# A change to a kernel

A Trainium2 kernel in raw Bass. Each change is traced through the code before it is run; then its result is given, and at the end why.

## The kernel

This version passes the check below. Parts that the changes do not touch are left out, as marked.

~~~python
from contextlib import ExitStack
import concourse.bass as bass
from concourse import mybir
F32 = mybir.dt.float32
BF16 = mybir.dt.bfloat16
U32 = mybir.dt.uint32
I32 = mybir.dt.int32
ALU = mybir.AluOpType
ACT = mybir.ActivationFunctionType
AX = mybir.AxisListType.X
P = 128
B, SEQ, D = 8, 256, 256
TILES = B * SEQ // P
SPARE = 4
KC = D // P
CTX = 77
H, HD, PAD = 16, 16, 32
HC = H // 4
VW = HD + 1
# ... lines 20 to 25 left out
TOPK = 32
NH1 = 64
LN_EPS = 1e-5
BIG = 3.0e38
PACKS = {
# ... lines 31 to 45 left out
ROWS = {
# ... lines 47 to 69 left out
def Bag(**things):
    return type("Bag", (), things)
def places(fields):
    at, out = 0, {}
    for name, n in fields:
        out[name] = (at, n)
        at += n
# ... lines 77 to 89 stand in the diff
    def lanes(self, name, n):
# ... lines 91 to 96 left out
    def __init__(self, pool, stage, trips, lanes, ahead=(), **per):
        self.stage, self.trips, self.lanes, self.per = stage, trips, lanes, per
        at = {n: pool.called(stage, n) for n in per}
        self.sems = {n: pool.lanes(at[n], lanes) for n in per}
        self.before = [(sem, value) for n in ("done", "zT") if n in pool.sems
                       for sem, value in zip(pool.sems[n], pool.raised[n]) if value]
# ... lines 103 to 107 left out
    def up(self, name, lane=0):
        return self.sems[name][lane], 1
    def at(self, name, lane, trip, n):
        k = self.per[name]
        assert n <= k, (self.stage, name, n, k)
        return self.sems[name][lane], trip * k + (self.base[name][lane] + n)
class Chain:
    def __init__(self, eng, sig, lane, trip, name="dve_step"):
        self.eng, self.sig, self.lane, self.trip, self.name, self.n = eng, sig, lane, trip, name, 0
# ... lines 117 to 122 left out
def cut(ap, **sizes):
# ... lines 124 to 126 left out
    def __init__(self, tensor, size, at=0):
        self.tensor, self.size, self.at = tensor, size, at
    def take(self, *shape, dt=None):
        n = 1
        for s in shape:
            n *= s
        words = n if dt is None else (n + 1) // 2
        ap = self.tensor[:, self.at:self.at + words]
        self.at += words
        assert self.at <= self.size, (self.at, self.size)
        if dt is not None:
            ap = ap.bitcast(dt)
        if len(shape) == 2:
            ap = ap.rearrange("p (a b) -> p a b", a=shape[0])
        if len(shape) == 3:
            ap = ap.rearrange("p (a b c) -> p a b c", a=shape[0], b=shape[1])
        return ap
def enter(k, eng, sig):
    for sem, value in sig.before:
        eng.wait_ge(sem, value)
    sem, value = k.loaded[sig.stage]
    if value:
        eng.wait_ge(sem, value)
def hold(k, eng, name):
    eng.sem_inc(k.held[name], 1)
# ... lines 152 to 157 left out
def w_of(k, stage, name, rows=None):
    at, n = k.pack[stage][name]
    ap = k.slot[stage][:, at:at + n]
    return ap if rows is None else ap.rearrange("p (r n) -> p r n", r=rows)
def row_of(k, stage, name):
    at, n = k.rows[stage][name]
    return k.rowslot[stage][0:1, at:at + n]
def spread_of(k, stage, name):
    at, n = k.spread[stage][name]
    return k.slot[stage][:, at:at + n]
def col_of(k, name, c=0, parts=P):
    at, _ = k.colpos[name]
    return k.cols[0:parts, at + c:at + c + 1]
def scalar_of(k, name, parts=P):
# ... lines 172 to 174 left out
    at, n = k.maskpos[name]
    return k.masks[:, at:at + n]
RSQRT_STEPS = 10
# ... lines 178 to 181 left out
    for _ in range(3):
# ... lines 183 to 188 left out
        ins = v.bn_stats(st[:, 6 * t:6 * t + 6], src[:, t, :])
# ... lines 190 to 192 left out
        ins = v.bn_aggr(st[:, 12 + 2 * t:14 + 2 * t], st[:, 6 * t:6 * t + 6])
# ... lines 194 to 197 left out
        ins = v.tensor_scalar(dst[:, t, :], src[:, t, :], st[:, 12 + 2 * t:13 + 2 * t], st[:, 18 + t:19 + t],
                              ALU.subtract, ALU.mult)
    return ins
def norms_plan(k, stage, split=0):
    earlier = STAGES[STAGES.index(stage) - 1]
    fresh = 0 if earlier in k.stats_ready else {"L0_attn": TILES, "L3_attn": 2}.get(stage, 4)
    return Bag(sig=Signals(k.signals, stage, 1, 1, dve_step=2 + (fresh > 0) + RSQRT_STEPS,
                           **({"n_step": 2 + RSQRT_STEPS} if split else {})),
               fresh=fresh, ready=k.stats_ready.get(earlier), split=split)
def stats_vector(k, dve, sig, lane, trip, lanes=2):
# ... lines 208 to 218 left out
        ins = v.bn_stats(of(t), k.xs[:, SPARE + t, :])
# ... lines 220 to 225 left out
        ins = v.bn_aggr(k.norm[:, t, :], of(t))
# ... lines 227 to 230 left out
def norms_part_vector(k, dve, s, part):
    v = k.nc.vector
    first, last = (0, s.split) if part == 0 else (s.split, TILES)
    ch = Chain(dve, s.sig, 0, 0, "n_step" if part else "dve_step")
    sem, value = s.ready
    dve.wait_ge(sem, value - (TILES - last) // 2)
    hold(k, dve, "vector")
    for t in range(first, last):
        ins = v.bn_aggr(k.norm[:, t, :], k.stats[:, 6 * (SPARE + t):6 * (SPARE + t + 1)])
    ch.link(ins)
    var = k.var[:, first:last]
    ch.link(v.tensor_scalar(var, k.norm[:, first:last, 1:2].rearrange("p t o -> p (t o)"), LN_EPS, None, ALU.add))
    rsqrt(k, ch.link, k.rstd[:, first:last], var, k.newton[:, first:last])
    ch.close()
# ... lines 245 to 248 left out
        ins = k.nc.vector.tensor_scalar(dst[:, t, :], x[:, t, :], norm[:, t, 0:1], rstd[:, t:t + 1], ALU.subtract,
                                        ALU.mult)
# ... lines 251 to 264 left out
        ins = k.nc.tensor.matmul(out, lhsT, rhs, start=start and i == 0, stop=i == n - 1)
    if row is not None:
        ins = k.nc.tensor.matmul(out, k.ones[0:1, 0:out.shape[0]], row, start=False, stop=True)
    return ins
def proj_feature(k, out, w, src, cols, n):
    return products(k, out, [(w[:, c, cols:cols + n], src[:, c, :]) for c in range(KC)])
def proj_token(k, out, src, t, w, row=None, kc=KC):
    return products(k, out, [(src[:, c, t:t + P], w[:, c, :]) for c in range(kc)], row)
def zT_tensor(k, pe, sig, trip, bufs, at=1):
# ... lines 274 to 276 left out
def zT_scalar(k, act, sig, trip, bufs, at=1):
    for lane, buf in enumerate(bufs):
        act.wait_ge(*sig.at("zT_ps", lane, trip, 1))
        k.nc.scalar.activation(buf.zT.rearrange("p c t -> p (c t)"), bank(k, lane, at), ACT.Copy)\
            .then_inc(*sig.up("zT", lane))
def lane_buffers(k, lanes=2):
    c = Carve(k.arena, k.arena_size)
    bufs = []
    for _ in range(lanes):
        bufs.append(Bag(z=c.take(2, D), zT=c.take(KC, SEQ), st=c.take(22)))
# ... lines 287 to 292 stand in the diff
               vw=PAD if wide else VW, scale=1.0 / 16.0 if wide else 0.25)
def step(a, n, at):
    return Bag(a=a, n=n, at=at % 2)
def narrow_signals(a):
    per = dict(kv_ps=1, kv=1, q_ps=1, q=1, s_ps=a.rounds, top=a.rounds, part=4, mT_ps=1, mT=1, t_ps=a.rounds,
               prob=a.rounds, o_ps=2, raw=2, back_ps=1, rec=1, o=1)
# ... lines 299 to 301 left out
def narrow_buffers(c, st, causal, zs=1, late=None):
    keys = 2 * (SEQ if causal else CTX)
    return Bag(stage=st, z=[c.take(2, D) for _ in range(zs)], zT=c.take(KC, SEQ), qT=[c.take(KC, SEQ) for _ in (0, 1)],
               kT=[c.take(KC, keys) for _ in (0, 1)], v=[c.take(1 + causal, H, VW) for _ in (0, 1)],
               m=c.take(2, 4, 4), rest=c.take(2, 4, 4), parts=c.take(2, 4, PAD, dt=BF16), mT=c.take(SEQ, dt=BF16),
               prob=(late or c).take(4, 4 * SEQ), prob1=(late or c).take(4, 512 * causal),
               raw=(late or c).take(4, SEQ), rec=(late or c).take(2, H), o=(late or c).take(2, D))
def keys_of(s, u):
    return s.kT[u.at][:, :, 0:2 * (SEQ if u.a.causal else CTX)]
def after(eng, s, u, name, i=1):
    if u is not None:
        eng.wait_ge(*s.sig.at(u.a.p + name, 0, u.n, i))
# ... lines 314 to 319 left out
def pair_scores_tensor(k, pe, s, u, before, r):
    qT, kT = s.qT[u.at], s.kT[u.at] if u.a.wide else keys_of(s, u)
# ... lines 322 to 364 left out
    k.nc.vector.tensor_reduce(out, src, AX, ALU.max).then_inc(*s.sig.up(u.a.p + "top"))
def split_tops_vector(k, dve, s, u):
    v = k.nc.vector
    part = lambda i: s.parts[:, :, :, i:12:3]
# ... lines 369 to 377 left out
def turn_tops_tensor(k, pe, s, u, b, at=0):
    after(pe, s, u, "part", 4)
    out = k.ps[:, b, at:at + P].bitcast(BF16)
    for t in (0, 1):
        ins = k.nc.tensor.transpose(out[:, t * P:(t + 1) * P], s.parts[:, t].rearrange("p i r -> p (i r)"),
                                    k.identb[:, :])
    ins.then_inc(*s.sig.up(u.a.p + "mT_ps"))
def turn_tops_scalar(k, act, s, u, b, at=0):
    after(act, s, u, "mT_ps")
    k.nc.scalar.activation(s.mT, k.ps[:, b, at:at + P].bitcast(BF16), ACT.Copy).then_inc(*s.sig.up(u.a.p + "mT"))
# ... lines 388 to 407 left out
    every, later, first, second = slice(0, SEQ), slice(P, SEQ), slice(0, P), slice(P, SEQ)
    if not u.a.causal:
        ins = turned_pair(k, s, u, r, every, slice(0, CTX), 0, True)
# ... lines 411 to 418 left out
        ins = turned_pair(k, s, u, r - 1, every, first, 0, False)
    ins.then_inc(*s.sig.up(u.a.p + "t_ps"))
def turned_probs_scalar(k, act, s, u, r):
    if not u.a.causal:
        out = s.prob[0:CTX, :, r * 512:(r + 1) * 512]
    elif r == 0:
        out = s.prob1
    else:
        out = s.prob[:, :, (r - 1) * 512:r * 512]
    after(act, s, u, "t_ps", r + 1)
    k.nc.scalar.activation(out, k.ps[0:u.a.nk, HI:HI + 4, :], ACT.Exp, scale=u.a.scale)\
        .then_inc(*s.sig.up(u.a.p + "prob"))
# ... lines 431 to 435 left out
        at = j % 2 * SEQ
# ... lines 437 to 471 left out
def flat(tile):
    return tile.rearrange("p c t -> p (c t)")
def context_kv_tensor(k, pe, s, u, b):
    ctxT = k.ctxT[:, :, u.n * CTX:(u.n + 1) * CTX]
    wk, wv = w_of(k, s.stage, "wk" + u.a.w, KC), w_of(k, s.stage, "wv" + u.a.w, KC)
    for c in range(KC):
        proj_feature(k, k.ps[:, b, c * P:c * P + CTX], wk, ctxT, c * P, P)
    products(k, k.ps[0:CTX, b, 256:512], [(ctxT[:, d, :], wv[:, d, :]) for d in range(KC)])\
        .then_inc(*s.sig.up(u.a.p + "kv_ps"))
# ... lines 481 to 498 left out
        ins = proj_feature(k, k.ps[:, b, c * SEQ:(c + 1) * SEQ], w_of(k, s.stage, "wk" + u.a.w, KC), s.zT, c * P, P)
# ... lines 500 to 507 left out
        ins = proj_token(k, k.ps[:, b, t * D:(t + 1) * D], s.zT, t * P, w_of(k, s.stage, "wv" + u.a.w, KC))
# ... lines 509 to 514 left out
def query_tensor(k, s, u, src, b):
    for c in range(KC):
        ins = proj_feature(k, k.ps[:, b, c * SEQ:(c + 1) * SEQ], w_of(k, s.stage, "wq" + u.a.w, KC), src, c * P, P)
    ins.then_inc(*s.sig.up(u.a.p + "q_ps"))
def query_scalar(k, act, s, u, b):
    after(act, s, u, "q_ps")
    for c in range(KC):
        ins = k.nc.scalar.activation(s.qT[u.at][:, c, :], k.ps[:, b, c * SEQ:(c + 1) * SEQ], ACT.Identity,
                                     bias=col_of(k, f"{s.stage}_bq{u.a.w}", c))
    ins.then_inc(*s.sig.up(u.a.p + "q"))
def turned_z_tensor(k, pe, s, u, b):
    after(pe, s, u, "z")
    turn_tensor(k, s.z[u.n % len(s.z)], k.ps[:, b, :]).then_inc(*s.sig.up(u.a.p + "zT_ps"))
def turned_z_scalar(k, act, s, u, b):
    after(act, s, u, "zT_ps")
    k.nc.scalar.activation(flat(s.zT), k.ps[:, b, :], ACT.Copy).then_inc(*s.sig.up(u.a.p + "zT"))
def turned_z_vector(k, dve, s, u, before):
    after(dve, s, before, "zT_ps")
    hold(k, dve, "vector")
    for t in (2 * u.n, 2 * u.n + 1):
        ins = k.nc.vector.tensor_scalar(s.z[u.n % len(s.z)][:, t % 2, :], k.xs[:, SPARE + t, :], k.norm[:, t, 0:1],
                                        k.rstd[:, t:t + 1], ALU.subtract, ALU.mult)
    ins.then_inc(*s.sig.up(u.a.p + "z"))
def token_out_tensor(k, s, src, w, b, kc=KC):
    for t in (0, 1):
        ins = proj_token(k, k.ps[:, b, t * D:(t + 1) * D], src, t * P, w, None, kc)
    return ins
# ... lines 542 to 545 left out
        ins = k.nc.vector.bn_stats(k.stats[:, 6 * (SPARE + t):6 * (SPARE + t + 1)], k.xs[:, SPARE + t, :])
# ... lines 547 to 564 left out
    at = lambda i: steps[i] if 0 <= i < len(steps) else None
# ... lines 566 to 569 left out
    s.oT, s.norms = late.take(KC, SEQ), norms_plan(k, st, READY)
    a = narrow("", False)
    s.steps = [step(a, n, n) for n in range(B)]
    s.sig = Signals(k.signals, st, B, 1, z=1, zT_ps=1, zT=1, oT_ps=1, oT=1, out_ps=1, biased=1, done=1, stats=1,
                    **narrow_signals(a))
# ... lines 575 to 578 left out
        now, last, older, soon, _ = neighbours(s.steps, p)
# ... lines 580 to 624 left out
        now, last, _, soon, _ = neighbours(s.steps, p)
# ... lines 626 to 647 left out
        now, last, _, soon, later = neighbours(s.steps, p)
# ... lines 649 to 710 left out
    return Bag(st=c.take(2, 6), mv=c.take(2, 2), var=c.take(2), rstd=c.take(2), t=c.take(2), z=c.take(2, D),
               zb=c.take(KC, SEQ, dt=BF16), u=c.take(KC * SEQ), power=c.take(KC * SEQ), near=c.take(KC * SEQ),
               q=c.take(KC, SEQ, dt=BF16), y=c.take(2, D, dt=BF16), kernel=c.take(KC, D, dt=BF16), scale=c.take(1),
               **{n: c.take(2) for n in ("r", "rh", "rl", "sh", "sl", "e", "part", "r1", "r2")})
# ... lines 715 to 739 left out
def fp8_products_tensor(k, pe, s, u, before, b=2):
# ... lines 741 to 745 left out
        ins = proj_token(k, k.ps[:, b, t * D:(t + 1) * D], s.f.q, t * P, s.f.kernel)
# ... lines 747 to 772 left out
    s.oT, s.hT, s.norms = c.take(KC, SEQ), hT, norms_plan(k, st)
# ... lines 774 to 777 left out
    s.steps = [step(kind, n, p) for p, (kind, n) in enumerate(order)]
# ... lines 779 to 920 left out
def L1_xattn_vector(k, dve, s):
# ... lines 922 to 932 left out
    for p in range(ends + 1):
# ... lines 934 to 996 left out
        if p == ends - 2:
# ... lines 998 to 1000 left out
            k.nc.vector.tensor_scalar(one.seen, mask_of(k, "keyC")[:, 0:P], 0.0, BIG, ALU.is_ge, ALU.mult)\
                .then_inc(*one.ready.up("seen"))
def L1_xattn_gpsimd(k, pool, s):
    enter(k, pool, s.sig)
    for n in range(B):
        bias_gpsimd(k, pool, s, n, "z", "bo2")
# ... lines 1007 to 1025 stand in the diff
             mT=1, drop=2, t_ps=2, prob=2, o_ps=2, raw=2, back_ps=1, rec=1, o=1, oT_ps=1, oT=1, out_ps=1, biased=1, done=1)
    f = dict(norm=13, z=1, zT_ps=1, zT=1, l_ps=1, l=1, step=6, shift=1, e=1, gate=1, h_ps=CHUNKS, th=CHUNKS, h=CHUNKS, u=CHUNKS,
             a=CHUNKS, turn=CHUNKS, aT=PAIRS_E, out_ps=1, out=1)
    s.setup = Signals(k.signals, "L0_xattn", 1, 1, ready=1)
    s.sig = Signals(k.signals, "L0_xattn", B, 1, done=1, stats=1, **{"x_" + name: i for name, i in x.items()},
# ... lines 1031 to 1035 left out
def all_scores_tensor(k, pe, s, u, t):
    for c in range(KC):
        for i in range(4):
            ins = k.nc.tensor.matmul(k.ps[:, HI + i, c * 2 * CTX:(c + 1) * 2 * CTX],
                                     s.qT[u.at][group(i), c, t * P:(t + 1) * P], s.kT[u.at][group(i), c, :], start=True,
                                     stop=True, skip_group_check=True)
    ins.then_inc(*s.sig.up("x_s_ps"))
def left_scalar(k, act, s, u, t):
    after(act, s, u, "s_ps", t + 1)
    k.nc.scalar.activation(s.left[t], k.ps[:, HI:HI + 4, 0:4 * CTX], ACT.Copy).then_inc(*s.sig.up("x_left"))
def drop_scalar(k, act, s, u, t):
    after(act, s, u, "cut", 8 * (t + 1))
    k.nc.scalar.activation(s.drop[t], s.left[t], ACT.Relu, bias=s.big).then_inc(*s.sig.up("x_drop"))
    after(act, s, u, "drop", t + 1)
def of_half(s, t, half):
    return cut(flat(s.left[t][:, 2 * half:2 * half + 2, :]), head=8)
def tops_of_half(s, t, half, i):
    return (s.later if i else s.top[:, t])[:, 8 * half:8 * half + 8, :]
def split_tops_gpsimd(k, pool, s, u):
    p, top = k.nc.gpsimd, s.top.rearrange("p t (i j) e -> p t i j e", i=4)[:, :, :, :, 0]
    part = lambda i: s.parts[:, :, :, i:12:3]
    done = s.sig.up("x_part")
    after(pool, s, u, "max", 10)
    if u.n:
        pool.wait_ge(*s.sig.at("x_mT_ps", 0, u.n - 1, 1))
    p.tensor_copy(part(0), top).then_inc(*done)
    after(pool, s, u, "part", 1)
    p.tensor_tensor(s.rest, top, part(0), ALU.subtract).then_inc(*done)
    after(pool, s, u, "part", 2)
    p.tensor_copy(part(1), s.rest).then_inc(*done)
    after(pool, s, u, "part", 3)
    p.tensor_tensor(part(2), s.rest, part(1), ALU.subtract).then_inc(*done)
def kept_scores_tensor(k, pe, s, u, r):
# ... lines 1069 to 1087 left out
def context_kv_scalar(k, act, s, u, b, first):
    after(act, s, u, "kv_ps")
    if first:
        src = cut(k.ps[:, b, 0:2 * P], chunk=KC)
        for c in range(KC):
            for ab in (0, 1):
                ins = k.nc.scalar.activation(s.kT[u.at][:, c, ab * CTX:(ab + 1) * CTX], src[:, c, 0:CTX], ACT.Identity,
                                             scale=col_of(k, "halves", ab), bias=s.kb[:, c, ab:ab + 1])
        ins.then_inc(*s.sig.up("x_k"))
    else:
        k.nc.scalar.activation(s.v[u.at][0:CTX, 0, :, 0:HD], cut(k.ps[0:CTX, b, 256:512], head=H), ACT.Copy)\
            .then_inc(*s.sig.up("x_v_sb"))
def context_v_gpsimd(k, pool, s, u):
    v = s.v[u.at][0:CTX, 0, :, 0:HD]
    after(pool, s, u, "v_sb")
    k.nc.gpsimd.tensor_tensor(v, v, cut(spread_of(k, s.stage, "bv")[0:CTX], head=H), ALU.add)\
        .then_inc(*s.sig.up("x_v"))
# ... lines 1105 to 1112 left out
def attended_bias_gpsimd(k, pool, s, u):
    x = x_at(k, u.n)
    after(pool, s, u, "z")
    k.nc.gpsimd.tensor_tensor(x, x, spread_of(k, s.stage, "bo").unsqueeze(1).broadcast_to([P, 2, D]), ALU.add)\
        .then_inc(*s.sig.up("x_biased"))
# ... lines 1118 to 1142 left out
def expert_down_tensor(k, pe, s, u, g):
# ... lines 1144 to 1149 left out
                                     stop=(g, e) == (PAIRS_E - 1, 1), skip_group_check=True)
# ... lines 1151 to 1169 stand in the diff
            for c in range(KC):
                pair_outputs_tensor(k, pe, s, last, older, c)
        if soon:
            if older:
                experts(pe, s, older, "out")
            turned_z_tensor(k, pe, s, soon, 3)
        if last:
# ... lines 1177 to 1180 left out
            token_out_tensor(k, s, s.oT, w_of(k, s.stage, "wo", KC), 2).then_inc(*s.sig.up("x_out_ps"))
# ... lines 1182 to 1213 left out
def expert_hidden_scalar(k, act, s, u, j):
# ... lines 1215 to 1220 left out
    k.nc.scalar.activation(f.th[i], h[:, 0:2 * EH], ACT.Tanh, scale=0.5).then_inc(*s.sig.up("f_th"))
# ... lines 1222 to 1224 left out
def expert_gated_scalar(k, act, s, u, j):
# ... lines 1226 to 1230 left out
    else:
        for e in (0, 1):
            ins = k.nc.scalar.activation(f.h3[i][:, e * EH:(e + 1) * EH], h[:, e * EH:(e + 1) * EH], ACT.Copy,
                                         scale=f.gate[:, t, 2 * g + e:2 * g + e + 1])
    ins.then_inc(*s.sig.up("f_h"))
def expert_aT_scalar(k, act, s, u, g):
    experts(act, s, u, "turn", 2 * g + 2)
# ... lines 1238 to 1254 stand in the diff
                pair_raw_scalar(k, act, s, last, c)
        if soon:
            turned_z_scalar(k, act, s, soon, 3)
        if last:
            after(act, s, last, "oT_ps")
            a(flat(s.oT), k.ps[:, 2, :], ACT.Copy).then_inc(*s.sig.up("x_oT"))
# ... lines 1261 to 1267 left out
        if last:
            experts(act, s, last, "zT_ps")
            a(flat(s.f.zT), k.ps[:, 0, :], ACT.Copy).then_inc(*s.sig.up("f_zT"))
# ... lines 1271 to 1288 left out
        if last:
# ... lines 1290 to 1293 left out
            a(flat(s.f.out), k.ps[:, 3, :], ACT.Copy).then_inc(*s.sig.up("f_out"))
# ... lines 1295 to 1324 left out
def expert_gates_vector(k, dve, s, u, i):
# ... lines 1326 to 1356 left out
    elif i == 6:
        experts(dve, s, u, "step", 5)
        v.reciprocal(f.rec, f.sums).then_inc(*link)
    else:
        experts(dve, s, u, "step", 6)
        v.scalar_tensor_tensor(f.gate, f.kept, 0.5, over(f.rec), ALU.mult, ALU.mult).then_inc(*s.sig.up("f_gate"))
# ... lines 1363 to 1366 left out
def attended_mean_vector(k, dve, s, u):
    after(dve, s, u, "rec")
    k.nc.vector.tensor_tensor(s.o.rearrange("p t (h e) -> p t h e", e=HD),
                              k.ps[:, LO:LO + 2, :].rearrange("p t (h e) -> p t h e", e=PAD)[:, :, :, 0:HD],
                              s.rec.unsqueeze(3).broadcast_to([P, 2, H, HD]), ALU.mult).then_inc(*s.sig.up("x_o"))
# ... lines 1372 to 1378 left out
def between_vector(k, dve, s, n, at):
    _, last, older, _, _ = neighbours(s.steps, n)
    if at == STATS_AT and older:
        batch_stats_vector(k, dve, s, older.n)
    if last and at == MEAN_AT:
        attended_rec_vector(k, dve, s, last)
    if last and at == MEAN_AT + 2:
        attended_mean_vector(k, dve, s, last)
    if last and at == DONE_AT:
        attended_done_vector(k, dve, s, last)
    if last and at == DONE_AT:
        for i in range(13):
            expert_norm_vector(k, dve, s, last, i)
# ... lines 1392 to 1438 stand in the diff
def expert_a_gpsimd(k, pool, s, u, j):
# ... lines 1440 to 1445 left out
    elif u.n and j == 0:
# ... lines 1447 to 1463 stand in the diff
                expert_a_gpsimd(k, pool, s, last, j)
# ... lines 1465 to 1498 left out
def inner_norm_vector(k, dve, s, u):
    v, z = k.nc.vector, s.z[u.n % 3]
    b1 = spread_of(k, s.stage, "ln1_b")
# ... lines 1502 to 1653 left out
GROUPS = NH1 // 4
# ... lines 1655 to 1657 left out
LAG, PROBS = 3, 5
# ... lines 1659 to 2088 left out
def memory_plan(k):
# ... lines 2090 to 2104 left out
    s.eT = [cut(sg[:, D:2 * D], c=KC) for sg in s.sg]
    s.aT = [c.take(HID // P, P), flat(front).rearrange("p (c t) -> p c t", c=HID // P)]
    s.b12_rest, s.b12 = flat(both[0])[:, 0:HID + D], flat(both[2])[:, 0:HID + D]
# ... lines 2108 to 2113 stand in the diff
    sig = lambda trips, **per: Signals(k.signals, "L0_attn", trips, 1, **per)
    s.setup = sig(1, kept=1, ready=1, rows=6)
# ... lines 2116 to 2121 left out
    s.memory = sig(B, m_ps=4, m_sg=4, mT=4, swaT_ps=1, swaT=1, om_ps=1, om=1, omT_ps=1, omT=1, g1_ps=1, g1=1, g2_ps=1,
                   g2=1, gated=1, merged=1, part=1, done=1, stats=1)
# ... lines 2124 to 2417 left out
def grad_sums_gpsimd(k, pool, s, g):
# ... lines 2419 to 2423 left out
        pool.wait_ge(*(s.gg.at("summed", 0, g.n - 1, 1) if g.n else s.gm.at("summed", 0, 0, 1)))
# ... lines 2425 to 2441 stand in the diff
def memory_swaT_tensor(k, pe, s, n):
    if n:
        pe.wait_ge(*s.memory.at("omT", 0, n - 1, 1))
# ... lines 2445 to 2475 stand in the diff
    pe.wait_ge(k.mem_loaded, 64)
    enter(k, pe, s.wm)
# ... lines 2478 to 2483 left out
    pe.wait_ge(*s.setup.at("ready", 0, 0, 1))
# ... lines 2485 to 2535 left out
    for c in range(HID // P):
        k.nc.tensor.matmul(k.ps[:, 0, c:c + 1], s.g_sum[:, c * P:(c + 1) * P], col_of(k, "one"), start=True, stop=True,
                           skip_group_check=True)
# ... lines 2539 to 2544 stand in the diff
            if n < B:
# ... lines 2546 to 2560 stand in the diff
    window_zT_scalar(k, act, s, first)
# ... lines 2562 to 2567 left out
    for p in range(B + 1):
# ... lines 2569 to 2590 left out
        if u:
# ... lines 2592 to 2597 stand in the diff
            if n < B:
# ... lines 2599 to 2619 stand in the diff
    a, b = s.a[0][0:3, :].bitcast(BF16)[:, 0:HID + D], s.a[1][0:3, :].bitcast(BF16)[:, 0:HID + D]
    src, rest, out = s.b12[0:3, :], s.b12_rest[0:3, :], s.bias_rows[0:3, :]
    v.tensor_copy(a, src).then_inc(*up)
    dve.wait_ge(*s.setup.at("rows", 0, 0, 1))
    v.tensor_tensor(rest, src, a, ALU.subtract).then_inc(*up)
    dve.wait_ge(*s.setup.at("rows", 0, 0, 2))
    v.tensor_copy(b, rest).then_inc(*up)
    v.tensor_scalar(out, a, pick(0), None, ALU.mult)
    dve.wait_ge(*s.setup.at("rows", 0, 0, 3))
    v.tensor_tensor(rest, rest, b, ALU.subtract).then_inc(*up)
    dve.wait_ge(*s.setup.at("rows", 0, 0, 4))
    v.scalar_tensor_tensor(out, b, pick(1), out, ALU.mult, ALU.add).then_inc(*up)
    dve.wait_ge(*s.setup.at("rows", 0, 0, 5))
    v.scalar_tensor_tensor(out, rest, pick(2), out, ALU.mult, ALU.add).then_inc(*up)
def L0_attn_vector(k, dve, s, x_loaded, const_loaded, n_const):
# ... lines 2635 to 2643 left out
    v.memset(s.keep, 0.0).then_inc(*s.setup.up("ready"))
# ... lines 2645 to 2655 left out
    dve.wait_ge(*s.setup.at("ready", 0, 0, 1))
    dve.wait_ge(*k.loaded["L0_attn"])
    v.tensor_scalar(s.minus, scalar_of(k, "theta"), -1.0, None, ALU.mult)
    v.tensor_scalar(s.keep, scalar_of(k, "alpha"), -1.0, 1.0, ALU.mult, ALU.add).then_inc(*s.setup.up("kept"))
    dve.wait_ge(*s.setup.at("kept", 0, 0, 1))
# ... lines 2661 to 2692 left out
    late(dve, Bag(sig=s.update, n=0), "db_ps")
    v.tensor_scalar(s.b2, s.b2_all, s.keep, None, ALU.mult)
    at, n = k.colpos["L0_attn_b1"]
    v.tensor_scalar(s.b1, k.cols[:, at:at + n], s.keep, None, ALU.mult).then_inc(*s.update.up("db"))
    dve.wait_ge(*s.update.at("db", 0, 0, 1))
# ... lines 2698 to 2714 stand in the diff
            v.tensor_tensor(s.g2, s.g2, s.om, ALU.mult).then_inc(*s.memory.up("part"))
            dve.wait_ge(*s.memory.at("part", 0, last, 1))
            dve.wait_ge(*s.memory.at("merged", 0, last, 1))
            v.tensor_tensor(x, x, s.g2, ALU.add).then_inc(*s.memory.up("done"))
            batch_stats_vector(k, dve, s, last)
def L0_attn_gpsimd(k, pool, s):
    pool.wait_ge(*s.setup.at("ready", 0, 0, 1))
# ... lines 2722 to 2733 stand in the diff
    c = Carve(k.arena, k.arena_size)
    buf = Bag(hT=c.take(E_SLOT_HID // P, SH_HALF), slotsT=c.take(KC, SLOTS), out=c.take(SC, D))
# ... lines 2736 to 2741 left out
    g = Bag(st=c.take(2, 6), mv=c.take(2, 2), var=c.take(2), rstd=c.take(2), t=c.take(2), z=c.take(2, D), zn=c.take(2, D),
            zT=c.take(KC, SEQ), a=c.take(KC, SEQ), b=c.take(KC, SEQ), c=c.take(KC, SEQ), prod=c.take(KC, SEQ),
            sum=c.take(KC, SEQ), ones=c.take(SEQ))
    norms = norms_plan(k, "L2_ffn", 2)
# ... lines 2746 to 2769 left out
def embeds_vector(k, dve, s, part):
    buf, v = s.buf, k.nc.vector
    if part == 0:
        s.embeds = Chain(dve, s.prep, 0, 0)
        dve.wait_ge(*k.loaded["L2_ffn"])
# ... lines 2775 to 3180 left out
FW = 2 * HD
# ... lines 3182 to 3649 left out
def build(nc, a):
    ctx = ExitStack()
    with ctx:
# ... lines 3653 to 3707 left out
        s["L0_attn"] = memory_plan(k)
        s["L0_xattn"] = selected_plan(k)
        s["L1_attn"] = block_plan(k)
        s["L1_xattn"] = turned_two_plan(k)
        s["L2_attn"] = width_one_plan(k)
        s["L2_xattn"] = turned_plan(k, "L2_xattn")
# ... lines 3714 to 3719 stand in the diff
        ends = {st: [(sem, value) for sem, value in zip(s[st].sig.sems["done"], s[st].sig.ends) if value]
                for st in s if st != "L0_xattn"}
        ends["L0_ffn"] = [s["L0_xattn"].sig.at("done", 0, B - 1, 1)]
# ... lines 3723 to 3733 left out
        def _(sp):
            def load(st):
                i = STAGES.index(st)
                if st in AT:
                    sp.wait_ge(*k.loaded[STAGES[i - 2]])
# ... lines 3739 to 3742 left out
                sem, _ = k.loaded[st]
# ... lines 3744 to 3950 left out
~~~

## The check

Each version is built for the chip and then run in the instruction-level simulator with its race detector on. The run must end, and the outputs must be finite and agree with the reference within bounds. A version can fail by a data race, a semaphore race, a deadlock, NaN or inf, wrong values, a read of memory that it has not written, or a refusal by the build. The simulator fills memory that was never written with NaN and refuses most reads of bytes that still belong to an earlier tile.

## Change 1, to the kernel above

~~~diff
--- before.py
+++ after.py
@@ -77,13 +77,15 @@
     return out, at
 COMMON = ("done", "dve_step", "z", "zT_ps", "zT", "qkv_ps", "q", "kv", "s_ps", "s_sb", "prob", "probT_ps", "probT_a",
           "probT_v", "o_ps", "raw", "back_ps", "o", "oT_ps", "oT", "out_ps", "ctx")
+MEMORY = ("m_ps", "m_sg", "mT", "swaT_ps", "swaT", "om_ps", "om", "omT_ps", "omT", "g1_ps", "g1", "g2_ps", "g2", "gated",
+          "merged", "part", "stats")
 class SignalPool:
     def __init__(self, nc, ctx):
         self.nc, self.ctx, self.sems, self.raised, self.own = nc, ctx, {}, {}, {}
     def called(self, stage, name):
         if name in COMMON:
             return name
-        if stage == "L2_attn" or name.startswith(("early_", "g_")):
+        if stage == "L2_attn" or name.startswith(("early_", "g_")) or (stage == "L0_attn" and name in MEMORY):
             return f"{name}_of_{stage}"
         own = self.own.setdefault(stage, {})
         return own.setdefault(name, f"of_stage_{len(own)}")
@@ -287,6 +289,7 @@
     return c, bufs
 LO, HI = 0, 4
 DOOR, LAST, HALF, UPPER = 25344, 13300, 12672, 17865
+Z_MEMORY, W1_END, BIAS_ROWS, FREE = 4224, 13952, 14858, 22218
 READY = TILES - 4
 def narrow(p, causal, w="", wide=False):
     return Bag(p=p, causal=causal, rounds=3 if causal else 2, nk=P if causal else CTX, w=w, wide=wide,
@@ -1007,19 +1010,24 @@
 CHUNKS = 10
 PAIRS_E = E_ALL // 2
 def selected_plan(k):
-    c = Carve(k.arena, k.arena_size)
-    s = Bag(stage="L0_xattn", norms=norms_plan(k, "L0_xattn"), z=[c.take(2, D) for _ in (0, 1)], zT=c.take(KC, SEQ),
-            qT=[c.take(KC, SEQ) for _ in (0, 1)], kT=[c.take(KC, 2 * CTX) for _ in (0, 1)],
-            v=[c.take(1, H, VW) for _ in (0, 1)], left=[c.take(4, 4 * CTX) for _ in (0, 1)],
-            top=c.take(2, 16, 8), later=c.take(16, 8), rest=c.take(2, 4, 4), drop=[c.take(4, 4 * CTX, dt=BF16) for _ in (0, 1)],
-            parts=c.take(2, 4, PAD, dt=BF16), mT=c.take(SEQ, dt=BF16), prob=c.take(4, 4 * SEQ), raw=c.take(4, SEQ),
-            rec=c.take(2, H), o=c.take(2, D), oT=c.take(KC, SEQ), kb=c.take(KC, 2), big=c.take(1),
-            minus=c.take(P, dt=BF16))
+    e, l = Carve(k.arena, k.arena_size, FREE), Carve(k.arena, k.arena_size)
+    s = Bag(stage="L0_xattn", norms=norms_plan(k, "L0_xattn", 4), zT=e.take(KC, SEQ), qT=[e.take(KC, SEQ) for _ in (0, 1)],
+            kT=[e.take(KC, 2 * CTX) for _ in (0, 1)], v=[e.take(1, H, VW) for _ in (0, 1)],
+            left=[e.take(4, 4 * CTX) for _ in (0, 1)], top=e.take(2, 16, 8), later=e.take(16, 8), kb=e.take(KC, 2),
+            big=e.take(1), minus=e.take(P, dt=BF16), rest=e.take(2, 4, 4), rec=e.take(2, H))
+    s.drop = [e.take(4, 4 * CTX, dt=BF16), Carve(k.arena, k.arena_size, BIAS_ROWS).take(4, 4 * CTX, dt=BF16)]
+    s.prob = l.take(4, 4 * SEQ)
+    l.at = Z_MEMORY
+    s.z = [l.take(2, D) for _ in (0, 1)]
+    s.parts, s.mT = l.take(2, 4, PAD, dt=BF16), l.take(SEQ, dt=BF16)
+    c = l
+    s.raw, s.o, s.oT = c.take(4, SEQ), c.take(2, D), c.take(KC, SEQ)
     s.f = Bag(st=c.take(2, 6), mv=c.take(2, 2), var=c.take(2), rstd=c.take(2), t=c.take(2), z=c.take(2, D),
               zT=c.take(KC, SEQ), l=c.take(2, 8), best=c.take(2, 8), keys=c.take(2, 8), kept=c.take(2, 8), e=c.take(2, 8),
               sums=c.take(2), rec=c.take(2), gate=c.take(2, 8), th=[c.take(2 * EH) for _ in (0, 1)],
               h1=[c.take(2 * EH) for _ in (0, 1)], h3=[c.take(2 * EH) for _ in (0, 1)],
               a=[c.take(2 * EH) for _ in range(4)], aT=[c.take(2, SEQ) for _ in (0, 1)], out=c.take(2, D))
+    assert c.at <= W1_END
     a = narrow("x_", False)
     s.steps = [step(a, n, n) for n in range(B)]
     x = dict(z=1, zT_ps=1, zT=1, q_ps=1, q=1, kv_ps=1, k=1, v_sb=1, v=1, s_ps=2, left=2, max=16, cut=16, part=4, mT_ps=1,
@@ -1151,19 +1159,12 @@
     if g == PAIRS_E - 1:
         ins.then_inc(*s.sig.up("f_out_ps"))
 def L0_selected_tensor(k, pe, s):
-    enter(k, pe, s.sig)
-    first = s.steps[0]
-    turned_z_tensor(k, pe, s, first, 3)
-    context_kv_tensor(k, pe, s, first, 2)
-    after(pe, s, first, "zT")
-    query_tensor(k, s, first, s.zT, 3)
-    after(pe, s, first, "q")
-    after(pe, s, first, "k")
-    all_scores_tensor(k, pe, s, first, 0)
-    after(pe, s, first, "left", 1)
-    all_scores_tensor(k, pe, s, first, 1)
+    after(pe, s, s.steps[1], "left", 2)
+    kept_scores_tensor(k, pe, s, s.steps[0], 0)
+    kept_scores_tensor(k, pe, s, s.steps[0], 1)
+    pe.wait_ge(*s.behind.memory.at("g2", 0, B - 1, 1))
     pe.wait_ge(*k.loaded["L0_ffn"])
-    for n in range(B + 1):
+    for n in range(1, B + 1):
         now, last, older, soon, _ = neighbours(s.steps, n)
         if last:
             after(pe, s, last, "v")
@@ -1238,17 +1239,9 @@
     k.nc.scalar.activation(flat(s.f.aT[g % 2]), k.ps[:, 2, :], ACT.Copy).then_inc(*s.sig.up("f_aT"))
 def L0_selected_scalar(k, act, s):
     a = k.nc.scalar.activation
-    enter(k, act, s.sig)
-    first = s.steps[0]
-    a(s.minus, k.identb[:, :], ACT.Copy, scale=-1.0)
-    turned_z_scalar(k, act, s, first, 3)
-    query_scalar(k, act, s, first, 3)
-    act.wait_ge(*s.setup.at("ready", 0, 0, 1))
-    context_kv_scalar(k, act, s, first, 2, True)
-    context_kv_scalar(k, act, s, first, 2, False)
-    for t in (0, 1):
-        left_scalar(k, act, s, first, t)
-    for n in range(B + 1):
+    for r in (0, 1):
+        turned_probs_scalar(k, act, s, s.steps[0], r)
+    for n in range(1, B + 1):
         now, last, _, soon, _ = neighbours(s.steps, n)
         if last:
             for c in range(KC):
@@ -1392,47 +1385,51 @@
         expert_z_vector(k, dve, s, last)
     if last and at in GATES_AT:
         expert_gates_vector(k, dve, s, last, GATES_AT.index(at))
-def L0_selected_vector(k, dve, s):
+def selected_constants_vector(k, s):
     v = k.nc.vector
-    enter(k, dve, s.sig)
     constants_vector(k, s)
     v.memset(s.big, 1.0e30)
-    v.memset(s.f.keys, BIG)
     at, _ = k.colpos["L0_xattn_bk"]
     halves, _ = k.colpos["halves"]
     v.tensor_tensor(s.kb, k.cols[:, at:at + KC].unsqueeze(2).broadcast_to([P, KC, 2]),
                     k.cols[:, halves:halves + 2].unsqueeze(1).broadcast_to([P, KC, 2]), ALU.mult)\
         .then_inc(*s.setup.up("ready"))
-    norms_vector(k, dve, s.norms)
-    for u in s.steps[0:2]:
-        turned_z_vector(k, dve, s, u, None)
-    for n in range(B):
-        u = s.steps[n]
-        for t in (0, 1):
-            for i in range(TOPK // 8):
-                at = 128 * t + 32 * i
-                for half in (0, 1):
-                    if i == 0 and half == 0:
-                        after(dve, s, u, "left", t + 1)
-                        if n and t == 0:
-                            dve.wait_ge(*s.sig.at("x_part", 0, n - 1, 2))
-                    if i:
-                        after(dve, s, u, "cut", 8 * t + 2 * i + half - 1)
-                    hold(k, dve, "vector")
-                    for h in range(8):
-                        ins = v.max(tops_of_half(s, t, half, i)[:, h, :], of_half(s, t, half)[:, h, :])
-                        if h == 7:
-                            ins.then_inc(*s.sig.up("x_max"))
-                        between_vector(k, dve, s, n, at + 8 * half + h)
-                for half in (0, 1):
-                    after(dve, s, u, "max", 8 * t + 2 * i + half + 1)
-                    hold(k, dve, "vector")
-                    for h in range(8):
-                        left = of_half(s, t, half)[:, h, :]
-                        ins = v.match_replace(left, tops_of_half(s, t, half, i)[:, h, :], left, -BIG)
-                        if h == 7:
-                            ins.then_inc(*s.sig.up("x_cut"))
-                        between_vector(k, dve, s, n, at + 16 + 8 * half + h)
+SELECT_FROM, SELECT_PARTS = 4, (24, 8, 16, 16)
+SELECTED = (B + 1 - SELECT_FROM) * sum(SELECT_PARTS)
+def selection_vector(k, dve, s, n, at):
+    u, t, i, r = s.steps[n], at // 128, at // 32 % 4, at % 32
+    half, h = r // 8 % 2, r % 8
+    left, tops = of_half(s, t, half)[:, h, :], tops_of_half(s, t, half, i)[:, h, :]
+    if r < 16:
+        if r == 0 and i == 0:
+            after(dve, s, u, "left", t + 1)
+            if n and t == 0:
+                dve.wait_ge(*s.sig.at("x_part", 0, n - 1, 2))
+        if h == 0:
+            if i:
+                after(dve, s, u, "cut", 8 * t + 2 * i + half - 1)
+            hold(k, dve, "vector")
+        ins = k.nc.vector.max(tops, left)
+        if h == 7:
+            ins.then_inc(*s.sig.up("x_max"))
+    else:
+        if h == 0:
+            after(dve, s, u, "max", 8 * t + 2 * i + half + 1)
+            hold(k, dve, "vector")
+        ins = k.nc.vector.match_replace(left, tops, left, -BIG)
+        if h == 7:
+            ins.then_inc(*s.sig.up("x_cut"))
+def early_selection_vector(k, dve, s, n, part):
+    start = (n - SELECT_FROM) * sum(SELECT_PARTS) + sum(SELECT_PARTS[:part])
+    for at in range(start, start + SELECT_PARTS[part]):
+        selection_vector(k, dve, s, at // 256, at % 256)
+def L0_selected_vector(k, dve, s):
+    k.nc.vector.memset(s.f.keys, BIG)
+    norms_part_vector(k, dve, s.norms, 1)
+    for n in range(SELECTED // 256, B):
+        for at in range(SELECTED % 256 if n == SELECTED // 256 else 0, 256):
+            selection_vector(k, dve, s, n, at)
+            between_vector(k, dve, s, n, at)
     for at in range(256):
         between_vector(k, dve, s, B, at)
     batch_stats_vector(k, dve, s, B - 1)
@@ -1447,17 +1444,15 @@
         pool.wait_ge(*s.sig.at("f_turn", 0, u.n - 1, CHUNKS))
     p.tensor_tensor(f.a[j % 4], f.h1[i], f.h3[i], ALU.mult).then_inc(*s.sig.up("f_a"))
 def L0_selected_gpsimd(k, pool, s):
-    enter(k, pool, s.sig)
-    context_v_gpsimd(k, pool, s, s.steps[0])
-    attended_bias_gpsimd(k, pool, s, s.steps[0])
+    pool.wait_ge(*s.norms.sig.at("n_step", 0, 0, 2 + RSQRT_STEPS))
     for n in range(B + 1):
         now, last, _, soon, later = neighbours(s.steps, n)
-        if soon:
+        if n and soon:
             context_v_gpsimd(k, pool, s, soon)
             attended_bias_gpsimd(k, pool, s, soon)
         if later:
             later_z_gpsimd(k, pool, s, later, now)
-        if now:
+        if n and now:
             split_tops_gpsimd(k, pool, s, now)
         if last:
             for j in range(CHUNKS):
@@ -2108,6 +2103,7 @@
     c.at = start
     s.mT = [c.take(HID // P, SEQ) for _ in (0, 1)]
     s.swaT, s.om, s.omT, s.g1, s.g2 = c.take(KC, SEQ), c.take(2, D), c.take(KC, SEQ), c.take(2, D), c.take(2, D)
+    assert c.at == FREE
     window = dict(q_ps=1, q=1, k_ps=1, k=1, v_ps=1, kv=1, s_ps=2, top=2, s_sb=2, prob=2, probT_ps=2, probT=2, o_ps=2,
                   rec=2, o=2, oT_ps=1, oT=1, swa_ps=1, swa=1)
     gradient = dict(h_ps=1, sg=1, a=1, slope=2, aT_ps=1, aT=1, pred_ps=1, e=1, eT_ps=1, eT=1, da_ps=1, g=1, summed=1)
@@ -2425,17 +2421,19 @@
     add(g_sum, g_sum, s.g[g.i][0:g.rows, :], ALU.add)
     add(e_sum, e_sum, s.e[g.i][0:g.rows, :], ALU.add).then_inc(*g.sig.up("summed"))
 def memory_hidden_tensor(k, pe, s, n, i):
-    if n:
-        pe.wait_ge(*s.memory.at("mT", 0, n - 1, i + 1))
+    if i >= 2:
+        pe.wait_ge(*s.memory.at("mT", 0, n, i - 1))
+    elif n:
+        pe.wait_ge(*s.memory.at("mT", 0, n - 1, i + 3))
     for c in (2 * i, 2 * i + 1):
-        ins = proj_feature(k, k.ps[:, 4 + i, c % 2 * SEQ:(c % 2 + 1) * SEQ], s.w1, s.zT_all[:, :, n * SEQ:(n + 1) * SEQ],
-                           c * P, P)
+        ins = proj_feature(k, k.ps[:, 2 + i % 2, c % 2 * SEQ:(c % 2 + 1) * SEQ], s.w1,
+                           s.zT_all[:, :, n * SEQ:(n + 1) * SEQ], c * P, P)
     ins.then_inc(*s.memory.up("m_ps"))
 def memory_out_tensor(k, pe, s, n, t):
     if t == 0:
         pe.wait_ge(*s.memory.at("mT", 0, n, 4))
         if n:
-            pe.wait_ge(*s.memory.at("om", 0, n - 1, 1))
+            pe.wait_ge(*s.memory.at("g2", 0, n - 1, 1))
     ins = proj_token(k, k.ps[:, 1, t * D:(t + 1) * D], s.mT[n % 2], t * P, s.w2, None, HID // P)
     if t:
         ins.then_inc(*s.memory.up("om_ps"))
@@ -2445,31 +2443,29 @@
     turn_tensor(k, s.swa_all[:, 2 * n:2 * n + 2, :], k.ps[:, 0, :]).then_inc(*s.memory.up("swaT_ps"))
 def memory_gate1_tensor(k, pe, s, n):
     pe.wait_ge(*s.memory.at("swaT", 0, n, 1))
-    if n:
-        pe.wait_ge(*s.memory.at("g1", 0, n - 1, 1))
-    token_out_tensor(k, s, s.swaT, w_of(k, "L0_attn", "lin1", KC), 2).then_inc(*s.memory.up("g1_ps"))
+    pe.wait_ge(*s.memory.at("om", 0, n, 1))
+    token_out_tensor(k, s, s.swaT, w_of(k, "L0_attn", "lin1", KC), 1).then_inc(*s.memory.up("g1_ps"))
 def memory_omT_tensor(k, pe, s, n):
     pe.wait_ge(*s.memory.at("om", 0, n, 1))
     pe.wait_ge(*s.memory.at("swaT", 0, n, 1))
     turn_tensor(k, s.om, k.ps[:, 0, :]).then_inc(*s.memory.up("omT_ps"))
 def memory_gate2_tensor(k, pe, s, n):
     pe.wait_ge(*s.memory.at("omT", 0, n, 1))
-    if n:
-        pe.wait_ge(*s.memory.at("g2", 0, n - 1, 1))
-    token_out_tensor(k, s, s.omT, w_of(k, "L0_attn", "lin2", KC), 3).then_inc(*s.memory.up("g2_ps"))
+    pe.wait_ge(*s.memory.at("g1", 0, n, 1))
+    token_out_tensor(k, s, s.omT, w_of(k, "L0_attn", "lin2", KC), 1).then_inc(*s.memory.up("g2_ps"))
 def memory_hidden_scalar(k, act, s, n, i):
     act.wait_ge(*s.memory.at("m_ps", 0, n, i + 1))
     if i == 0 and n >= 2:
         act.wait_ge(*s.memory.at("om_ps", 0, n - 2, 1))
     for c in (2 * i, 2 * i + 1):
-        ins = k.nc.scalar.activation(s.mT[n % 2][:, c, :], k.ps[:, 4 + i, c % 2 * SEQ:(c % 2 + 1) * SEQ], ACT.Sigmoid,
+        ins = k.nc.scalar.activation(s.mT[n % 2][:, c, :], k.ps[:, 2 + i % 2, c % 2 * SEQ:(c % 2 + 1) * SEQ], ACT.Sigmoid,
                                      bias=s.b1[:, c:c + 1])
     ins.then_inc(*s.memory.up("m_sg"))
 def memory_hidden_vector(k, dve, s, n, i):
     dve.wait_ge(*s.memory.at("m_sg", 0, n, i + 1))
     for c in (2 * i, 2 * i + 1):
         mT = s.mT[n % 2][:, c, :]
-        ins = k.nc.vector.scalar_tensor_tensor(mT, k.ps[:, 4 + i, c % 2 * SEQ:(c % 2 + 1) * SEQ], s.b1[:, c:c + 1], mT,
+        ins = k.nc.vector.scalar_tensor_tensor(mT, k.ps[:, 2 + i % 2, c % 2 * SEQ:(c % 2 + 1) * SEQ], s.b1[:, c:c + 1], mT,
                                                ALU.add, ALU.mult)
     ins.then_inc(*s.memory.up("mT"))
 def L0_attn_tensor(k, pe, s):
@@ -2539,6 +2535,7 @@
     k.nc.tensor.matmul(k.ps[:, 1, 0:D], s.ones, s.e_sum, start=True, stop=True).then_inc(*s.update.up("db_ps"))
     pe.wait_ge(*s.pair.at("dw1", 0, B - 1, 4))
     pe.wait_ge(*s.update.at("db", 0, 0, 2))
+    one = s.ahead
     for n in range(B + 1):
         last = n - 1 if n else None
         for i in range(4):
@@ -2546,15 +2543,43 @@
                 memory_hidden_tensor(k, pe, s, n, i)
             if last is None:
                 continue
+            if i == 1 and n == 5:
+                after(pe, one, one.steps[0], "left", 2)
+            if i == 1 and n in (3, 5):
+                turned_z_tensor(k, pe, one, one.steps[n // 2 - 1], 4)
+            if i == 2 and n == 7:
+                after(pe, one, one.steps[1], "left", 1)
+                turn_tops_tensor(k, pe, one, one.steps[0], HI, 3 * P)
             if i < 2:
                 memory_out_tensor(k, pe, s, last, i)
+            if i == 0 and n == 4:
+                after(pe, one, one.steps[0], "left", 1)
+                all_scores_tensor(k, pe, one, one.steps[0], 1)
             if i == 1:
                 memory_swaT_tensor(k, pe, s, last)
+            if i == 1 and n in (3, 5):
+                after(pe, one, one.steps[n // 2 - 1], "zT")
+                query_tensor(k, one, one.steps[n // 2 - 1], one.zT, 6)
             if i == 2:
                 memory_gate1_tensor(k, pe, s, last)
                 memory_omT_tensor(k, pe, s, last)
             if i == 3:
                 memory_gate2_tensor(k, pe, s, last)
+            if i == 3 and n == 1:
+                pe.wait_ge(*k.loaded["L0_xattn"])
+                context_kv_tensor(k, pe, one, one.steps[0], 5)
+            if i == 3 and n == 2:
+                context_kv_tensor(k, pe, one, one.steps[1], 7)
+            if i == 3 and n in (3, 6):
+                u = one.steps[n // 3 - 1]
+                after(pe, one, u, "q")
+                after(pe, one, u, "k")
+                for v in one.steps[0:2]:
+                    after(pe, one, v, "v_sb")
+                all_scores_tensor(k, pe, one, u, 0)
+            if i == 0 and n == 8:
+                after(pe, one, one.steps[0], "mT")
+                all_scores_tensor(k, pe, one, one.steps[1], 1)
 def L0_attn_scalar(k, act, s):
     m, first = s.mem, s.units[0]
     window_q_scalar(k, act, s, m)
@@ -2592,6 +2617,9 @@
             window_oT_scalar(k, act, s, u)
             window_swa_scalar(k, act, s, u)
     act.wait_ge(*s.update.at("db", 0, 0, 2))
+    one = s.ahead
+    u, v = one.steps[0:2]
+    k.nc.scalar.activation(one.minus, k.identb[:, :], ACT.Copy, scale=-1.0)
     for n in range(B + 1):
         last = n - 1 if n else None
         for i in range(4):
@@ -2599,21 +2627,41 @@
                 memory_hidden_scalar(k, act, s, n, i)
             if last is None:
                 continue
+            if i == 0 and n in (2, 3):
+                act.wait_ge(*one.setup.at("ready", 0, 0, 1))
+                context_kv_scalar(k, act, one, one.steps[n - 2], 1 + 2 * n, True)
+                context_kv_scalar(k, act, one, one.steps[n - 2], 1 + 2 * n, False)
+            if i == 1 and n == 4:
+                left_scalar(k, act, one, u, 1)
+            if i == 1 and n in (3, 5):
+                turned_z_scalar(k, act, one, one.steps[n // 2 - 1], 4)
+            if i == 0 and n in (6, 8):
+                drop_scalar(k, act, one, u, n // 2 - 3)
+            if i == 0 and n == 7:
+                left_scalar(k, act, one, v, 0)
+            if i == 3 and n == 7:
+                turn_tops_scalar(k, act, one, u, HI, 3 * P)
+            if i == 1 and n == 8:
+                left_scalar(k, act, one, v, 1)
             if i == 1:
                 act.wait_ge(*s.memory.at("swaT_ps", 0, last, 1))
                 k.nc.scalar.activation(flat(s.swaT), k.ps[:, 0, :], ACT.Copy).then_inc(*s.memory.up("swaT"))
+            if i == 2 and n in (3, 5):
+                query_scalar(k, act, one, one.steps[n // 2 - 1], 6)
             if i == 2:
                 act.wait_ge(*s.memory.at("g1_ps", 0, last, 1))
                 if last:
                     act.wait_ge(*s.memory.at("merged", 0, last - 1, 1))
-                k.nc.scalar.activation(flat(s.g1), k.ps[:, 2, :], ACT.Sigmoid).then_inc(*s.memory.up("g1"))
+                k.nc.scalar.activation(flat(s.g1), k.ps[:, 1, :], ACT.Sigmoid).then_inc(*s.memory.up("g1"))
                 act.wait_ge(*s.memory.at("omT_ps", 0, last, 1))
                 k.nc.scalar.activation(flat(s.omT), k.ps[:, 0, :], ACT.Copy).then_inc(*s.memory.up("omT"))
             if i == 3:
                 act.wait_ge(*s.memory.at("g2_ps", 0, last, 1))
                 if last:
                     act.wait_ge(*s.memory.at("done", 0, last - 1, 1))
-                k.nc.scalar.activation(flat(s.g2), k.ps[:, 3, :], ACT.Sigmoid).then_inc(*s.memory.up("g2"))
+                k.nc.scalar.activation(flat(s.g2), k.ps[:, 1, :], ACT.Sigmoid).then_inc(*s.memory.up("g2"))
+            if i == 3 and n == 3:
+                left_scalar(k, act, one, u, 0)
 def bias_rows_vector(k, dve, s):
     v, up = k.nc.vector, s.setup.up("rows")
     pick = lambda i: k.ident[0:3, i:i + 1]
@@ -2698,17 +2746,28 @@
     v.scalar_tensor_tensor(s.b2, k.ps[:, 1, 0:D], s.minus, s.b2, ALU.mult, ALU.add)
     v.scalar_tensor_tensor(s.b1, k.ps[:, 0, 0:n], s.minus, s.b1, ALU.mult, ALU.add).then_inc(*s.update.up("db"))
     dve.wait_ge(*s.update.at("db", 0, 0, 2))
+    one = s.ahead
+    selected_constants_vector(k, one)
     for n in range(B + 1):
         last = n - 1 if n else None
         for i in range(4):
             if n < B:
                 memory_hidden_vector(k, dve, s, n, i)
+            if n == 3 and i == 0:
+                norms_part_vector(k, dve, one.norms, 0)
+                turned_z_vector(k, dve, one, one.steps[0], None)
+            if n == 3 and i == 2:
+                turned_z_vector(k, dve, one, one.steps[1], None)
+            if n >= SELECT_FROM and i < 2:
+                early_selection_vector(k, dve, one, n, i)
             if last is not None and i == 1:
                 dve.wait_ge(*s.memory.at("om_ps", 0, last, 1))
                 if last:
                     dve.wait_ge(*s.memory.at("omT_ps", 0, last - 1, 1))
                 v.tensor_tensor(s.om, cut(k.ps[:, 1, :], t=2), s.b2.unsqueeze(1).broadcast_to([P, 2, D]), ALU.add)\
                     .then_inc(*s.memory.up("om"))
+            if n >= SELECT_FROM and i in (1, 2):
+                early_selection_vector(k, dve, one, n, i + 1)
         if last is not None:
             x = x_at(k, last)
             dve.wait_ge(*s.memory.at("g2", 0, last, 1))
@@ -2722,12 +2781,20 @@
     grad_sums_gpsimd(k, pool, s, tile_of(s, None))
     for t in range(TILES):
         grad_sums_gpsimd(k, pool, s, tile_of(s, t))
+    one = s.ahead
+    pool.wait_ge(*k.loaded["L0_xattn"])
     for n in range(B):
         x = x_at(k, n)
         pool.wait_ge(*s.memory.at("g1", 0, n, 1))
         k.nc.gpsimd.tensor_tensor(s.g1, s.g1, s.swa_all[:, 2 * n:2 * n + 2, :], ALU.mult).then_inc(*s.memory.up("gated"))
         pool.wait_ge(*s.memory.at("gated", 0, n, 1))
         k.nc.gpsimd.tensor_tensor(x, x, s.g1, ALU.add).then_inc(*s.memory.up("merged"))
+        if 2 <= n <= 3:
+            context_v_gpsimd(k, pool, one, one.steps[n - 2])
+        if 3 <= n <= 4:
+            attended_bias_gpsimd(k, pool, one, one.steps[n - 3])
+        if n == 5:
+            split_tops_gpsimd(k, pool, one, one.steps[0])
 def in_steps(n):
     return n if 0 <= n < B else None
 def slots_plan(k):
@@ -3714,6 +3781,7 @@
         s["L2_ffn"] = slots_plan(k)
         s["L3_xattn"] = features_plan(k)
         s["L3_ffn"] = coupling_plan(k)
+        s["L0_attn"].ahead, s["L0_xattn"].behind = s["L0_xattn"], s["L0_attn"]
         s["L2_attn"].ahead, s["L2_xattn"].ahead, s["L3_xattn"].ahead = s["L2_xattn"], s["L2_ffn"], s["L3_ffn"]
         s["L2_ffn"].ahead, s["L3_xattn"].behind = s["L3_xattn"], s["L2_ffn"]
         s["L1_xattn"].ahead, s["L2_attn"].behind = s["L2_attn"], s["L1_xattn"]
~~~

### Trace

1. Hunks in order.
- MEMORY gives the memory-phase names private semaphores in stage L0_attn.
- Constants Z_MEMORY 4224, W1_END 13952, BIAS_ROWS 14858 and FREE 22218 are added.
- `selected_plan` places its buffers afresh, and `norms_plan` gets split 4.
- The selected-stage tensor, scalar, vector and gpsimd bodies lose their prologues. The tensor and scalar loops start at n=1.
- `memory_plan` asserts `c.at == FREE`.
- Hidden products move from banks 4..7 to banks 2 and 3. Gates move from banks 2 and 3 to bank 1.
- - The memory loops on all four compute engines gain early L0_xattn work, tensor's and scalar's in banks 4..7.
- `ahead` and `behind` are linked in `build`.

2. Semaphores. `called` gives non-COMMON names `of_stage_k` by position, so L0_attn and L0_xattn share them. Is any memory name still shared while both stages run? The dict has m_ps, m_sg, mT, swaT_ps, swaT, om_ps, om, omT_ps, omT, g1_ps, g1, g2_ps, g2, gated, merged, part, done and stats. MEMORY lists all but done, which is COMMON and is raised for L0_xattn only later. The shared window and gradient names were raised before the `db` point on the tensor and vector engines. `n_step` now takes the first own name of L0_xattn, where L0_attn probably has `kept`, which the vector engine raises.

3. Hidden banks. Bank 2 serves i=0 and 2; bank 3 serves i=1 and 3.
- At n=0, i=2 waits mT 1 and i=3 waits mT 2.
- At n=1, i=0 waits `mT(0, 3)` and i=1 waits `mT(0, 4)`. mT is raised by the vector engine after its PSUM read, and that read follows m_sg. Each reuse is covered.
- Could the first use at n=0 race an earlier reader of banks 2 and 3? Tensor has waited dw1 4 and `update.db` 2. The window code that names the last scalar reader is left out, so this stays open.

4. Bank 1 chain: out(n) waits g2(n-1); vector reads and raises om(n); gate1 waits om(n); scalar reads and raises g1(n); gate2 waits g1(n); scalar raises g2(n). At n=8, last=7, the same chain holds. Bank 0 goes swaT, omT, then next swaT after `omT(n-1)`. Closed.

5. Cycle check in the memory loop. Tensor i=2 waits mT(n,1), which vector issues at i=0 of the same n, before any wait on gates of that trip. Vector waits om_ps at i=1; tensor issued it in i=0 and 1. Vector's tail waits g2(last) and merged(last); gpsimd raises merged before its added block. No cycle here.

6. Early key/value. Tensor writes bank 5 at n=1 and bank 7 at n=2. Scalar reads bank `1 + 2 * n`: 5 at n=2 and 7 at n=3. Gpsimd n=2 and 3 wait v_sb. The weights are covered by `pe.wait_ge(*k.loaded["L0_xattn"])`, and gpsimd has its own load wait for `bv`.

7. Early z. At vector n=3, `norms_part_vector` part 0 covers tiles 0..3. It waits value-(16-4)//2, which is value-6; with eight batch stats that is 2. Batch 0 was finished at the tail of n=1 and batch 1 at n=2. z 0 and z 1 use two buffers. Gpsimd adds bias to x 0 at n=3 and x 1 at n=4 only after z.

8. Banks 4..7, by hand.
- n=3: zT in bank 4, scalar reads, query in bank 6, scalar reads. Then scores t=0 after q, k and both v_sb, so banks 5 and 7 are drained.
- n=3, i=3: scalar takes left 0. n=4: scores t=1 after left 1; scalar takes left 1 at i=1.
- n=5, i=1: tensor waits left 2, then writes bank 4 and bank 6 again.
- n=6, i=3: scores t=0 of step 1. Scalar copies them at n=7, i=0.
- n=7, i=2: tops transpose in bank 4, columns 384..512, after left 1 of step 1. Scores reach column 308 only.
- n=8, i=0: waits mT, then scores t=1; scalar copies at i=1.
Every write follows the previous reader's semaphore.

9. Does the transpose clearing a bank's bits hurt a sum? The Trainium skill's PSUM page says a 2-byte transpose overwrites and clears the bank's bits. No group is open in bank 4, since the step 1 scores are complete and copied.

10. Selection counts. Parts sum to 64, and n=4..8 gives 320, so step 0 is complete and step 1 reaches position 64.
- n=4 needs left 1 (scalar n=3). n=6 reaches 128 and needs left 2 (scalar n=4). n=8 reaches 256 and needs left 1 of step 1 (scalar n=7), plus x_part 2 of step 0.
- Gpsimd splits after `max` 10, which is t=1, i=0, second half, inside vector n=6 part 0 (24 positions). Vector does not wait on the split until n=8.
- Drop 0 waits cut 8, reached at vector n=5. Drop 1 waits cut 16, reached at vector n=7; scalar asks at n=8.
`left[0]` is rewritten at n=7 after drop 0, `left[1]` at n=8 after drop 1. Closed.

11. The resumed loop starts at n=1, at=64, so `between_vector` misses positions 0..63 of n=1. If MEAN_AT were under 64, `rec` of step 0 would never rise and the kernel would hang. MEAN_AT is left out. The mean needs drop, two score rounds, exp and outputs first, which suits a later position.

12. Space. The e part is 512+1024+616+544+2464+256+128+4+1+64+32+32 = 5677, plus drop 616 = 6293, ending at 28511 words. The arena size is not printed. mT to g2 take 6656, so they start at 15562. drop[1] takes 14858..15474. The bias rows hold 1280 bf16, or 640 words if HID is 1024 (eight chunks), and end at 15498; they serve the gradient.

13. Overlays. z, parts and mT take 1280 words at 4224. prob takes 0..4096 and is written by scalar after its own g2(7), so tensor reads of the memory phase are over. If `swa_all` lay there, gpsimd's multiply for batch 7 (`gated`) would be unordered with prob, since scalar waits no `merged(7)`. The carve of `swa_all` and `zT_all` is left out. If `zT_all` lies there, it is safe. `f.keys` is written by vector after merged(7) and g2(7), safe in either case.

14. Selected stage. Tensor waits left 2 of step 1 before `kept_scores` in banks 4..7, and waits g2(7) before low banks. Gpsimd waits n_step 12, equal to 2 links plus 10, before `later_z_gpsimd`, so later norms are ready. Context and bias for step 1 are skipped at n=0, matching the early calls; `split_tops` of step 0 likewise.

15. Weighing: no printed line yields a fault. Open places are, in the order met, the arena end, the first use of banks 2 and 3, the prob overlay and MEAN_AT. The riskiest printed access is the z transpose and query write to banks 4 and 6 at n=5, closed by `after(pe, one, one.steps[0], "left", 2)`. A pass is forecast, with a data race as the main alternative.

Verdict before the run: it passes the check (chance of passing: 66 in 100).

### Result

The version passed the check. It also gave the right result on a Trainium2 chip.

## Why change 1 passed

A near version deadlocked:

~~~text
DeadlockException: Deadlock detected!
simulate(): machine quiescent with 20 timeline(s) still parked — deadlock:
  core 0 I-17241: parked on SemWait { wait: SyncWait { sync_type: semaphore, id: 165, ant_name: Some("g1_ps_of_L0_attn_0"), wait_mode: sem_ge_imm, wait_value: Some(7), wait_reg: None }, receive_overhead_ns: 4 }
  core 0 I-21441: parked on SemWait { wait: SyncWait { sync_type: semaphore, id: 157, ant_name: Some("m_sg_of_L0_attn_0"), wait_mode: sem_ge_imm, wait_value: Some(32), wait_reg: None }, receive_overhead_ns: 7 }
[cut]
~~~

From that version to this one:

~~~diff
--- before.py
+++ after.py
@@ -2549,4 +2549,5 @@
                 turned_z_tensor(k, pe, one, one.steps[n // 2 - 1], 4)
             if i == 2 and n == 7:
+                after(pe, one, one.steps[1], "left", 1)
                 turn_tops_tensor(k, pe, one, one.steps[0], HI, 3 * P)
             if i < 2:
@@ -2577,6 +2578,6 @@
                     after(pe, one, v, "v_sb")
                 all_scores_tensor(k, pe, one, u, 0)
-            if i == 3 and n == 7:
-                after(pe, one, one.steps[1], "left", 1)
+            if i == 0 and n == 8:
+                after(pe, one, one.steps[0], "mT")
                 all_scores_tensor(k, pe, one, one.steps[1], 1)
 def L0_attn_scalar(k, act, s):
@@ -2639,6 +2640,7 @@
             if i == 0 and n == 7:
                 left_scalar(k, act, one, v, 0)
-            if i == 0 and n == 8:
+            if i == 3 and n == 7:
                 turn_tops_scalar(k, act, one, u, HI, 3 * P)
+            if i == 1 and n == 8:
                 left_scalar(k, act, one, v, 1)
             if i == 1:
@@ -2792,5 +2794,5 @@
         if 3 <= n <= 4:
             attended_bias_gpsimd(k, pool, one, one.steps[n - 3])
-        if n == 6:
+        if n == 5:
             split_tops_gpsimd(k, pool, one, one.steps[0])
 def in_steps(n):
~~~

The rule comes from the code and the message: work that an engine must finish before it can continue may not depend on a later product of that engine. At n=7, i=2, tensor calls `turn_tops_tensor`, which starts with `after(pe, s, u, "part", 4)`. Only then does it reach `memory_gate1_tensor` for last=6.

The near version split the tops on gpsimd under `if n == 6:`. That block follows `pool.wait_ge(*s.memory.at("g1", 0, n, 1))`, which for n=6 needs g1 at 7. Tensor waits for the parts, scalar for the gate product `g1_ps` at 7, and gpsimd for g1. The message shows `g1_ps_of_L0_attn_0` parked at 7 (I-17241, likely scalar). It also shows `m_sg_of_L0_attn_0` at 32 (I-21441, likely vector), which is 7·4+4, the n=7, i=3 hidden step behind the blocked scalar. The tensor and gpsimd waits are cut from the message.

This version has `if n == 5:`. The split then needs only g1 at 6, which scalar raises in trip 6 from tensor's `g1_ps` of the same trip, and `max` 10, made in vector trip 6 part 0. Both can finish before tensor's wait at trip 7.

The trace in hindsight. The forecast was right. Step 10 came nearest: it places `max` 10 in vector n=6 part 0, but never sets gpsimd's wait for g1 of batch 5 against tensor's wait for `part` 4. Step 5 closes with "No cycle here" over the memory loop and leaves the early transpose out, so the real risk was not closed. Steps 3, 7, 11, 12 and 13 rested on left-out lines or guesses: the first use of banks 2 and 3, the stats value, MEAN_AT, HID and the arena end, and the overlays. The run found no fault in any of them, and the chip's result was right.

To carry over. When early work of a next stage is threaded into a loop on several in-order queues, write for each added wait the trip in which its producer runs, and list what that producer's queue waits for first. Check that none of it is issued behind the added wait.
